# A change to a kernel

A Trainium2 kernel in Tile for eight cores. Each change is traced through the code before it is run; then its result is given, and at the end why.

## The reference

~~~python
import numpy as np
import jax
import jax.numpy as jnp
def _softmax(x, axis=-1):
    return jax.nn.softmax(x, axis=axis)
def _gelu(x):
    return jax.nn.gelu(x, approximate=True)
def _silu(x):
    return jax.nn.silu(x)
def _sigmoid(x):
    return jax.nn.sigmoid(x)
def _layernorm(x, axis=-1, eps=1e-05):
    m = jnp.mean(x, axis=axis, keepdims=True)
    v = jnp.var(x, axis=axis, keepdims=True)
    return (x - m) / jnp.sqrt(v + eps)
def _scatter_add(tgt, idx, src, axis=0):
    return tgt.at[idx].add(src)
def _segment_sum(src, seg, n):
    return jax.ops.segment_sum(src, seg, n)
kernel_name = 'mk_prb_d1_jaxref_r4_4d471f'
def setup_float32(seed: int=0):
    np.random.seed(seed)
    _w = jnp.asarray
    def _L0_attn_setup():
        import jax, jax.numpy as jnp
        import numpy as np
        B, T, D, N, R = (2, 512, 256, 16, 64)
        key = jax.random.key(0)
        ks = jax.random.split(key, 8)
        sc = 0.02
        return {'x': jax.random.normal(ks[0], (B, T, D), jnp.float32), 'W_in': jax.random.normal(ks[1], (2 * D, D), jnp.float32) * sc, 'conv_w': jax.random.normal(ks[2], (D, 3), jnp.float32) * sc, 'W_x': jax.random.normal(ks[3], (R + 2 * N, D), jnp.float32) * sc, 'W_dt': jax.random.normal(ks[4], (D, R), jnp.float32) * sc, 'b_dt': jnp.ones((D,), jnp.float32), 'A_log': jnp.full((D, N), -2.0, jnp.float32), 'D_param': jnp.ones((D,), jnp.float32), 'W_C': jax.random.normal(ks[5], (D, N), jnp.float32) * sc, 'W_out': jax.random.normal(ks[6], (D, D), jnp.float32) * sc}
    _L0_attn_in = _L0_attn_setup()
    def _L0_ffn_setup():
        import jax, jax.numpy as jnp
        import numpy as np
        B, C, D = (2, 512, 256)
        I = 512
        E, K = (8, 2)
        CF = 1.25
        key = jax.random.key(0)
        k1, k2, k3, k4 = jax.random.split(key, 4)
        scale = 0.02
        return {'hidden_states': jax.random.normal(k1, (B, C, D), jnp.float32), 'Wg': jax.random.normal(k2, (E, D), jnp.float32) * scale, 'W1': jax.random.normal(k3, (E, D, 2 * I), jnp.float32) * scale, 'W2': jax.random.normal(k4, (E, I, D), jnp.float32) * scale}
    _L0_ffn_in = _L0_ffn_setup()
    _d = {'L0_attn_x': _L0_attn_in['x'], 'L0_attn_W_in': _L0_attn_in['W_in'], 'L0_attn_conv_w': _L0_attn_in['conv_w'], 'L0_attn_W_x': _L0_attn_in['W_x'], 'L0_attn_W_dt': _L0_attn_in['W_dt'], 'L0_attn_b_dt': _L0_attn_in['b_dt'], 'L0_attn_A_log': _L0_attn_in['A_log'], 'L0_attn_D_param': _L0_attn_in['D_param'], 'L0_attn_W_C': _L0_attn_in['W_C'], 'L0_attn_W_out': _L0_attn_in['W_out'], 'L0_ffn_Wg': _L0_ffn_in['Wg'], 'L0_ffn_W1': _L0_ffn_in['W1'], 'L0_ffn_W2': _L0_ffn_in['W2']}
    _x0 = _d['L0_attn_x']
    _d['L0_attn_x'] = jax.random.normal(jax.random.fold_in(jax.random.key(0), 1), (1, 4096, 256), dtype=_x0.dtype)
    del _x0
    return _d
def reference_float32(L0_attn_x, L0_attn_W_in, L0_attn_conv_w, L0_attn_W_x, L0_attn_W_dt, L0_attn_b_dt, L0_attn_A_log, L0_attn_D_param, L0_attn_W_C, L0_attn_W_out, L0_ffn_Wg, L0_ffn_W1, L0_ffn_W2):
    def _L0_attn_ref(x, W_in, conv_w, W_x, W_dt, b_dt, A_log, D_param, W_C, W_out):
        import jax, jax.numpy as jnp
        import numpy as np
        B, T, D, N, R = (2, 512, 256, 16, 64)
        xz = jnp.einsum('btd,ed->bte', x, W_in)
        xc, z = jnp.split(xz, 2, axis=-1)
        xp = jnp.pad(xc, ((0, 0), (1, 1), (0, 0)))
        xconv = xp[:, :-2] * conv_w[:, 0] + xp[:, 1:-1] * conv_w[:, 1] + xp[:, 2:] * conv_w[:, 2]
        xs = jax.nn.silu(xconv)
        x_dbl = jnp.einsum('btd,ed->bte', xs, W_x)
        dt_param = x_dbl[..., :R]
        Bp = x_dbl[..., R:R + N]
        Cp = x_dbl[..., R + N:]
        dt = jax.nn.softplus(dt_param @ W_dt.T + b_dt) + 1e-05
        A_disc = jnp.exp(-jnp.exp(A_log)[None, None] * dt[..., None])
        Bx = Bp[:, :, None, :] * dt[..., None] * xs[..., None]
        C = Cp @ W_C.T
        def step(s, inp):
            A_t, Bx_t = inp
            s = A_t * s + Bx_t
            return (s, s.sum(-1))
        s0 = jnp.zeros((x.shape[0], D, N), x.dtype)
        _, ssum = jax.lax.scan(step, s0, (A_disc.transpose(1, 0, 2, 3), Bx.transpose(1, 0, 2, 3)))
        ssum = ssum.transpose(1, 0, 2)
        y = C * ssum + D_param * xs
        return jnp.einsum('btd,ed->bte', y, W_out) * jax.nn.silu(z)
    def _L0_ffn_ref(hidden_states, Wg, W1, W2):
        import jax, jax.numpy as jnp
        import numpy as np
        B, C, D = (2, 512, 256)
        I = 512
        E, K = (8, 2)
        CF = 1.25
        Bx, Cx, d = hidden_states.shape
        N = Bx * Cx
        cap = int(N * K * CF / E)
        x = hidden_states.reshape(N, d)
        logits = x @ Wg.T
        top_v, top_i = jax.lax.top_k(logits, K)
        gates = jax.nn.softmax(top_v, axis=-1)
        flat_e = top_i.reshape(N * K)
        gates_f = gates.reshape(N * K)
        tok = jnp.repeat(jnp.arange(N), K)
        onehot = jax.nn.one_hot(flat_e, E, dtype=jnp.int32)
        pos = jnp.cumsum(onehot, axis=0) - 1
        pos_f = jnp.take_along_axis(pos, flat_e[:, None], axis=1)[:, 0]
        keep = pos_f < cap
        pos_safe = jnp.where(keep, pos_f, cap)
        exp_batches = jnp.zeros((E, cap, d), x.dtype).at[flat_e, pos_safe].set(x[tok], mode='drop')
        h = jnp.einsum('ecd,edf->ecf', exp_batches, W1)
        inp, gate = jnp.split(h, 2, axis=-1)
        h = jax.nn.gelu(inp, approximate=False) * gate
        exp_out = jnp.einsum('eci,eid->ecd', h, W2)
        gathered = exp_out[flat_e, jnp.minimum(pos_safe, cap - 1)]
        contrib = jnp.where(keep, gates_f, 0.0)[:, None] * gathered
        out = jax.ops.segment_sum(contrib, tok, num_segments=N)
        return out.reshape(Bx, Cx, d)
    x = L0_attn_x
    xn = _layernorm(x, axis=-1)
    x = x + _L0_attn_ref(xn, L0_attn_W_in, L0_attn_conv_w, L0_attn_W_x, L0_attn_W_dt, L0_attn_b_dt, L0_attn_A_log, L0_attn_D_param, L0_attn_W_C, L0_attn_W_out) + _L0_ffn_ref(xn, L0_ffn_Wg, L0_ffn_W1, L0_ffn_W2)
    return x
_drawn_inputs = setup_float32
def setup_float32(seed=0):
    import zlib
    import numpy as np
    out = dict(_drawn_inputs(seed))
    spreads = {'L0_attn_b_dt': (1.0, 0.6), 'L0_attn_A_log': (-2.0, 0.6), 'L0_attn_D_param': (1.0, 0.6)}
    factors = {'L0_attn_W_in': 8.0,
     'L0_attn_conv_w': 8.0,
     'L0_attn_W_x': 8.0,
     'L0_attn_W_C': 8.0,
     'L0_attn_W_out': 8.0,
     'L0_ffn_Wg': 29.056,
     'L0_ffn_W1': 25.376,
     'L0_ffn_W2': 25.32}
    for name, (base, spread) in spreads.items():
        noise = np.random.default_rng([zlib.crc32(name.encode()), seed]).standard_normal(out[name].shape)
        drawn = base * np.exp(spread * noise) if base else spread * noise
        out[name] = jnp.asarray(drawn.astype(out[name].dtype))
    for name, factor in factors.items():
        out[name] = (out[name] * factor).astype(out[name].dtype)
    return out
def setup_inputs():
    return {k: jnp.asarray(v).astype(jnp.bfloat16) for k, v in setup_float32(0).items()}
def reference(**inputs):
    out = reference_float32(**{k: v.astype(jnp.float32) for k, v in inputs.items()})
    return jax.tree.map(lambda v: v.astype(jnp.bfloat16), out)
~~~

## The kernel

This version passes the check below.

~~~python
import math
from contextlib import ExitStack
import numpy as np
import ml_dtypes
import concourse.bass as bass
import concourse.tile as tile
from concourse import mybir
from concourse.expressions import smax, smin
AF = mybir.ActivationFunctionType
ALU = mybir.AluOpType
AX = mybir.AxisListType
BF = mybir.dt.bfloat16
F32 = mybir.dt.float32
G8 = [list(range(8))]
T, D, E, CAP = 4096, 256, 8, 1280
NK = 4
CHK = T // NK
LN_EPS = 1e-5
DT_EPS = 1e-5
UNITS = [(0, e) for e in range(E)] + [(1, e) for e in (3, 4, 5, 6, 7, 0, 1, 2)]
def input_shard_spec():
    return {}
def _tables(nc):
    bf = ml_dtypes.bfloat16
    ident = np.eye(128, dtype=np.float32)
    upper = np.triu(np.ones((128, 128), np.float32), 1)
    sel = np.zeros((128, 2, 32), np.float32)
    for p in range(128):
        for h in range(2):
            sel[p, h, h * 16 + p // 8] = 1.0
    cst = np.concatenate([ident, upper, sel.reshape(128, 64)], axis=1)
    percore = np.zeros((8, 8, 2), np.float32)
    for c in range(8):
        for p in range(8):
            side, k = divmod(p, 4)
            gone = (side == 0 and k == 0 and c == 0) or (side == 1 and k == 3 and c == 7)
            percore[c, p, 0] = 0.0 if gone else 1.0
            percore[c, p, 1] = 1.0 if p < c else 0.0
    return (nc.inline_tensor(cst.astype(bf), name="cst_tab"),
            nc.inline_tensor(percore, name="percore_tab"))
def kernel(tc, ins, outs):
    nc = tc.nc
    out = outs[0]
    x = ins["L0_attn_x"]
    cst_d, pc_d = _tables(nc)
    V, S, PE, PL = nc.vector, nc.scalar, nc.tensor, nc.gpsimd
    groups = [(0, 1), (1, 4)]
    du_d = [nc.dram_tensor(f"du_d{i}", [16, 4, b - a, 8, 128], BF) for i, (a, b) in enumerate(groups)]
    g_d = nc.dram_tensor("g_d", [8, NK, 128], BF)
    b_d = [nc.dram_tensor(f"b_d{i}", [16, b - a, 8, 128], BF) for i, (a, b) in enumerate(groups)]
    pid = nc.sync.partition_id()
    with ExitStack() as st:
        st.enter_context(tc.manual_schedule())
        cp = st.enter_context(tc.tile_pool(name="const", bufs=1))
        wk = st.enter_context(tc.tile_pool(name="work", bufs=2))
        ps = st.enter_context(tc.tile_pool(name="ps", bufs=2, space=bass.MemoryType.PSUM))
        ph = st.enter_context(tc.tile_pool(name="ph", bufs=1, space=bass.MemoryType.PSUM))
        pacc = st.enter_context(tc.tile_pool(name="pacc", bufs=1, space=bass.MemoryType.PSUM))
        def pst(shape, dt, name):
            return ps.tile(shape, dt, name=name, tag="ps")
        ab = [0]
        def pht(shape, dt, name):
            ab[0] ^= 1
            return ph.tile(shape, dt, name=name, tag=f"ph{ab[0]}")
        warm = cp.tile([128, 512], BF, name="warm")
        V.memset(warm[:], 0.0)
        S.preload_act_table_set("natural_log_exp_and_others")
        x2 = x[0]
        xt = cp.tile([128, NK, D], BF, name="xt")
        xr = x2.rearrange("(k r) d -> r k d", k=NK)
        nc.sync.dma_start(xt[:], xr[bass.ds(pid * 128, 128)])
        win = cp.tile([128, 4, D], BF, name="win")
        S.dma_start(win[:], ins["L0_attn_W_in"][:, :].rearrange("(a p) d -> p a d", p=128))
        cst = cp.tile([128, 320], BF, name="cst")
        PL.dma_start(cst[:], cst_d[:, :])
        ident = cst[:, 0:128]
        upper = cst[:, 128:256]
        sel = cst[:, 256:320].rearrange("p (h m) -> p h m", h=2)
        cw = cp.tile([128, 2, 3], BF, name="cw")
        S.dma_start(cw[:], ins["L0_attn_conv_w"][:, :].rearrange("(a p) d -> p a d", p=128))
        hal = cp.tile([8, D], BF, name="hal")
        pc = cp.tile([8, 2], F32, name="pc")
        nc.sync.dma_start(pc[:], pc_d[bass.ds(pid, 1)].rearrange("o p c -> (o p) c"))
        nc.sync.dma_start(hal[0:1], x2[bass.ds(smax(pid * 128 - 1, 0), 1)])
        nc.sync.dma_start(hal[1:4], x2[bass.ds(pid * 128 + CHK - 1, 2 * CHK + 1)][0:2 * CHK + 1:CHK])
        nc.sync.dma_start(hal[4:7], x2[bass.ds(pid * 128 + 128, 2 * CHK + 1)][0:2 * CHK + 1:CHK])
        nc.sync.dma_start(hal[7:8], x2[bass.ds(smin(pid * 128 + 128 + 3 * CHK, T - 1), 1)])
        wx = cp.tile([96, D], BF, name="wx")
        S.dma_start(wx[:], ins["L0_attn_W_x"][:, :])
        wg = cp.tile([8, D], BF, name="wg")
        nc.sync.dma_start(wg[:], ins["L0_ffn_Wg"][:, :])
        wdt = cp.tile([128, 2, 64], BF, name="wdt")
        PL.dma_start(wdt[:], ins["L0_attn_W_dt"][:, :].rearrange("(a p) d -> p a d", p=128))
        bdt = cp.tile([1, D], BF, name="bdt")
        PL.dma_start(bdt[:], ins["L0_attn_b_dt"][:][None])
        wc = cp.tile([128, 2, 128], BF, name="wc")
        PL.memset(wc[:], 0.0)
        PL.dma_start(wc[:, :, 96:112], ins["L0_attn_W_C"][:, :].rearrange("(a p) d -> p a d", p=128))
        alog = cp.tile([128, 2, 2], BF, name="alog")
        for h in range(2):
            for nh in range(2):
                nc.sync.dma_start(alog[:, h, nh:nh + 1],
                                  ins["L0_attn_A_log"][bass.ds(pid * 16 + h * 128, 16), nh * 8:nh * 8 + 8][:, :, None])
        dpr = cp.tile([128, 2], BF, name="dpr")
        PL.dma_start(dpr[:], ins["L0_attn_D_param"][:].rearrange("(a p) -> p a", p=128))
        wout = cp.tile([128, 2, D], BF, name="wout")
        PL.dma_start(wout[:], ins["L0_attn_W_out"][:, :].rearrange("(a p) d -> p a d", p=128))
        w1, w2 = {}, {}
        def load_expert(e, eng=nc.sync, part=None):
            if part != 1:
                w1[e] = wk.tile([128, 2, 1024], BF, name="w1", bufs=5)
                w2[e] = wk.tile([128, 4, D], BF, name="w2", bufs=5)
            if part != 1:
                eng.dma_start(w1[e][:], ins["L0_ffn_W1"][e].rearrange("(k p) f -> p k f", p=128))
            if part != 0:
                eng.dma_start(w2[e][:], ins["L0_ffn_W2"][e].rearrange("(k p) f -> p k f", p=128))
        load_expert(0)
        load_expert(1)
        ones = cp.tile([128, 512], BF, name="ones")
        PL.memset(ones[:], 1.0)
        cbias = cp.tile([128, 1], F32, name="cbias")
        V.memset(cbias[:], LN_EPS)
        mv = cp.tile([128, NK + 1, 2], F32, name="mv")
        V.memset(mv[:, 0], 1.0)
        wxT = cp.tile([128, 2, 112], BF, name="wxT")
        V.memset(wxT[:], 0.0)
        cwf = cp.tile([128, 2, 3], F32, name="cwf")
        V.tensor_copy(cwf[:], cw[:])
        dg = cp.tile([128, 2, 3, 128], BF, name="dg")
        for a in range(2):
            for j in range(3):
                V.tensor_scalar(dg[:, a, j], ident, cwf[:, a, j:j + 1], None, op0=ALU.mult)
        def transposes(src_views):
            pt = pst([128, 8, 128], BF, "pt")
            for q, v in enumerate(src_views):
                PE.transpose(pt[:, q], v, ident)
            return pt
        def spin(n):
            dum = pst([128, 512], F32, "dum")
            for _ in range(n):
                PE.matmul(dum[:], warm[:, 0:128], warm[:], start=True, stop=True)
        spin(8)
        wcT = cp.tile([128, 2, 2, 3, 128], BF, name="wcT")
        pws = []
        for dk in range(2):
            pw = pht([128, 2, 512], F32, "pw")
            for a in range(2):
                PE.matmul(pw[:, a, 0:384], win[:, a, dk * 128:dk * 128 + 128], dg[:, a].rearrange("p j e -> p (j e)"), start=True, stop=True)
            pws.append(pw)
        S.copy(wcT[:, 0].rearrange("p a j e -> p a (j e)"), pws[0][:, :, 0:384])
        wdT = cp.tile([64, 2, 128], BF, name="wdT")
        wgT = cp.tile([128, 2, 8], BF, name="wgT")
        stt = cp.tile([128, NK + 1, 6], F32, name="stt")
        lnv = cp.tile([128, NK + 1], F32, name="lnv")
        rstd = cp.tile([128, NK + 1], F32, name="rstd")
        xn = cp.tile([128, NK, D], BF, name="xn")
        hn = cp.tile([8, D], BF, name="hn")
        xnT = cp.tile([128, 2, NK, 132], BF, name="xnT")
        def stats(k):
            V.bn_stats(stt[:, k + 1], xt[:, k])
            V.bn_aggr(mv[:, k + 1], stt[:, k + 1])
        def norm(k):
            V.tensor_scalar(xn[:, k], xt[:, k], mv[:, k + 1, 0:1], rstd[:, k + 1:k + 2], op0=ALU.subtract, op1=ALU.mult)
        def rs(q0, q1):
            S.activation(lnv[:, q0:q1], mv[:, q0:q1, 1], AF.Ln, bias=cbias[:])
            S.activation(rstd[:, q0:q1], lnv[:, q0:q1], AF.Exp, scale=-0.5)
        xs = cp.tile([128, 2, 512], BF, name="xs")
        xd = cp.tile([112, 512], BF, name="xd")
        du = [cp.tile([128, 4, b - a, 128], BF, name=f"du{i}") for i, (a, b) in enumerate(groups)]
        xT = cp.tile([128, NK, 2, 128], BF, name="xT")
        wzT = cp.tile([128, 2, 2, 128], BF, name="wzT")
        woT = cp.tile([128, 2, 2, 128], BF, name="woT")
        wcpT = cp.tile([128, 2, 128], BF, name="wcpT")
        sz = cp.tile([128, NK, D], BF, name="sz")
        class Coll:
            def __init__(self, stream, outs_):
                self.ctx = tc.collective(replica_groups=G8, shared_outs=outs_, sems=1, stream=stream)
                self.cc = self.ctx.__enter__()
                self.outs, self.n = outs_, 0
            def send(self, o, i, **kw):
                self.n += self.cc.remote_dma_broadcast_einops(o, i, remote_sem=self.cc.sems[0], **kw)
            def done(self):
                self.cc.wait_inc(self.cc.sems[0], self.n, acquire=self.outs)
                self.ctx.__exit__(None, None, None)
        def conv(g, part=None, pcv=None):
            k0, k1 = groups[g]
            w = (k1 - k0) * 128
            if pcv is None:
                pcv = pht([128, 2, 512], F32, "pcv")
            for a in (range(2) if part is None else (part,)):
                i = 0
                for j in range(3):
                    for dk in range(2):
                        PE.matmul(pcv[:, a, 0:w], wcT[:, dk, a, j], xnT[:, dk, k0:k1, 1 + j:129 + j], start=(i == 0), stop=(i == 5))
                        i += 1
            if part != 0:
                S.activation(xs[:, :, k0 * 128:k1 * 128], pcv[:, :, 0:w], AF.Silu)
            return pcv
        pds = {}
        def xdbl(g):
            k0, k1 = groups[g]
            cs, w = slice(k0 * 128, k1 * 128), (k1 - k0) * 128
            pxd = pst([112, 512], F32, "pxd")
            for a in range(2):
                PE.matmul(pxd[:, 0:w], wxT[:, a], xs[:, a, cs], start=(a == 0), stop=(a == 1))
            V.tensor_copy(xd[:, cs], pxd[:, 0:w])
            pd = pht([128, 2, 512], F32, "pd")
            for a in range(2):
                PE.matmul(pd[:, a, 0:w], bdt[:, a * 128:a * 128 + 128], ones[0:1, 0:w], start=True, stop=False)
                PE.matmul(pd[:, a, 0:w], wdT[:, a], xd[0:64, cs], start=False, stop=True)
            pds[g] = pd
        def dtu(g, part):
            k0, k1 = groups[g]
            cs, w = slice(k0 * 128, k1 * 128), (k1 - k0) * 128
            duf = du[g][:].rearrange("p q k t -> p q (k t)")
            if part == 0:
                pds[g] = (pds[g], wk.tile([128, 2, 384], F32, name="sp", bufs=1))
                S.activation(pds[g][1][:, :, 0:w], pds[g][0][:, :, 0:w], AF.Softplus)
                return
            sp = pds[g][1]
            V.tensor_scalar(duf[:, 0:2], sp[:, :, 0:w], DT_EPS, None, op0=ALU.add)
            V.tensor_tensor(duf[:, 2:4], duf[:, 0:2], xs[:, :, cs], op=ALU.mult)
        def fw(g, cc):
            k0, k1 = groups[g]
            cc.send(b_d[g][:], xd[64:80, k0 * 128:k1 * 128].rearrange("p (k t) -> p k t", k=k1 - k0), repeat="R n k t -> S n k R t")
            cc.send(du_d[g][:], du[g][:], rearrange="R (S a) q k t -> S a q k R t")
            cc.done()
        ld = {}
        def big(name):
            return wk.tile([128, 2, CHK], BF, name=name)
        def c_load(k):
            g = 0 if k < 1 else 1
            kk = k - groups[g][0]
            dtb, ub, bb = big("dtb"), big("ub"), big("bb")
            for nh in range(2):
                nc.sync.dma_start(dtb[:, nh], du_d[g][:, nh, kk].rearrange("a r t -> a (r t)")[:, None].to_broadcast([16, 8, CHK]))
                nc.sync.dma_start(bb[:, nh], b_d[g][nh * 8:nh * 8 + 8, kk].rearrange("n r t -> n (r t)")[None].to_broadcast([16, 8, CHK]))
                nc.sync.dma_start(ub[:, nh], du_d[g][:, 2 + nh, kk].rearrange("a r t -> a (r t)")[:, None].to_broadcast([16, 8, CHK]))
            ld[k] = (dtb, ub, bb)
        stats(0)
        early = pacc.tile([128, 8, 128], BF, name="early", tag="b1")
        for k in range(NK):
            for dk in range(2):
                PE.transpose(early[:, 2 * k + dk], xt[:, k, dk * 128:dk * 128 + 128], ident)
        pw_ = pst([128, 8, 128], BF, "pw_")
        for a in range(2):
            PE.transpose(pw_[:, a, 0:96], wx[:, a * 128:a * 128 + 128], ident[0:96, 0:96])
            PE.transpose(pw_[0:64, 2 + a], wdt[:, a], ident)
        late = pacc.tile([128, 8, 128], BF, name="late", tag="b0")
        for dk in range(2):
            for a in range(2):
                PE.transpose(late[:, 2 * dk + a], win[:, 2 + a, dk * 128:dk * 128 + 128], ident)
                PE.transpose(late[:, 4 + 2 * dk + a], wout[:, a, dk * 128:dk * 128 + 128], ident)
        spin(5)
        stats(1)
        stats(2)
        V.tensor_scalar(hal[:], hal[:], pc[:, 0:1], None, op0=ALU.mult)
        V.bn_stats(stt[0:8, 0], hal[:])
        V.bn_aggr(mv[0:8, 0], stt[0:8, 0])
        rs(0, 2)
        S.copy(wcT[:, 1].rearrange("p a j e -> p a (j e)"), pws[1][:, :, 0:384])
        stats(3)
        rs(2, 5)
        S.copy(wxT[:, :, 0:80], pw_[:, 0:2, 0:80])
        S.copy(wxT[:, :, 96:112], pw_[:, 0:2, 80:96])
        S.copy(wdT[:], pw_[0:64, 2:4])
        S.preload_act_table_set("silu_and_others")
        norm(0)
        V.tensor_scalar(hn[:], hal[:], mv[0:8, 0, 0:1], rstd[0:8, 0:1], op0=ALU.subtract, op1=ALU.mult)
        pxn = pht([128, 8, 128], BF, "pxn")
        for dk in range(2):
            PE.transpose(pxn[:, dk], xn[:, 0, dk * 128:dk * 128 + 128], ident)
            PE.transpose(pxn[:, 2 + dk, 0:8], hn[:, dk * 128:dk * 128 + 128], ident[0:8, 0:8])
        spin(2)
        V.tensor_copy(xnT[:, :, 0, 2:130], pxn[:, 0:2])
        V.tensor_copy(xnT[:, :, :, 1], pxn[:, 2:4, 0:4])
        V.tensor_copy(xnT[:, :, :, 130], pxn[:, 2:4, 4:8])
        cfw = Coll("fw", [du_d[0][:], b_d[0][:]])
        for k in range(1, NK):
            norm(k)
        V.tensor_copy(wzT[:].rearrange("p a b d -> p (a b) d"), late[:, 0:4])
        V.tensor_copy(woT[:].rearrange("p a b d -> p (a b) d"), late[:, 4:8])
        conv(0)
        pt = transposes([xn[:, k, dk * 128:dk * 128 + 128] for dk in range(2) for k in range(1, NK)])
        spin(2)
        S.preload_act_table_set("softplus")
        xdbl(0)
        V.tensor_copy(xnT[:, :, 1:NK, 2:130], pt[:, 0:6].rearrange("p (a k) t -> p a k t", a=2))
        V.tensor_copy(xT[:].rearrange("p k a t -> p (k a) t"), early[:])
        dtu(0, 0)
        S.preload_act_table_set("silu_and_others")
        dtu(0, 1)
        fw(0, cfw)
        c_load(0)
        pw_ = pst([128, 4, 128], BF, "pw_")
        for a in range(2):
            PE.transpose(pw_[:, a, 0:8], wg[:, a * 128:a * 128 + 128], ident[0:8, 0:8])
            PE.transpose(pw_[:, 2 + a], wc[:, a], ident)
        V.tensor_copy(wgT[:], pw_[:, 0:2, 0:8])
        V.tensor_copy(wcpT[:], pw_[:, 2:4])
        pcv = conv(1, 0)
        lps = pst([128, NK + 1, 8], F32, "lps")
        for k in range(NK):
            for dk in range(2):
                PE.matmul(lps[:, k], xT[:, k, dk], wgT[:, dk], start=(dk == 0), stop=(dk == 1))
        for dk in range(2):
            PE.matmul(lps[:, NK], ones[:, 0:128], wgT[:, dk], start=(dk == 0), stop=(dk == 1))
        conv(1, 1, pcv)
        sw = cp.tile([128, 8], F32, name="sw")
        lg = cp.tile([128, NK, 8], F32, name="lg")
        tmp = cp.tile([128, NK, 8], F32, name="tmp")
        sh = [128, NK, 8]
        V.tensor_copy(sw[:], lps[:, NK])
        V.tensor_tensor(tmp[:], sw[:, None, :].to_broadcast(sh), mv[:, 1:NK + 1, 0:1].to_broadcast(sh), op=ALU.mult)
        V.tensor_tensor(lg[:], lps[:, 0:NK], tmp[:], op=ALU.subtract)
        V.tensor_tensor(lg[:], lg[:], rstd[:, 1:NK + 1, None].to_broadcast(sh), op=ALU.mult)
        top = cp.tile([128, NK, 8], F32, name="top")
        for k in range(NK):
            V.max(top[:, k], lg[:, k])
        mask = cp.tile([128, NK, 8], BF, name="mask")
        V.tensor_tensor(mask[:], lg[:], top[:, :, 1:2].to_broadcast(sh), op=ALU.is_ge)
        cps = pst([1, 32], F32, "cps")
        PE.matmul(cps[:], ones[:, 0:1], mask[:].rearrange("p k e -> p (k e)"), start=True, stop=True)
        ex = cp.tile([128, NK, 8], F32, name="ex")
        V.tensor_tensor(ex[:], lg[:], top[:, :, 0:1].to_broadcast(sh), op=ALU.subtract)
        V.tensor_tensor(tmp[:, :, 0], top[:, :, 1], top[:, :, 0], op=ALU.subtract)
        V.scalar_tensor_tensor(ex[:], ex[:], 2.0, tmp[:, :, 0:1].to_broadcast(sh), op0=ALU.mult, op1=ALU.subtract)
        S.activation(ex[:], ex[:], AF.Tanh, scale=0.5)
        cnt = cp.tile([1, 32], BF, name="cnt")
        V.tensor_copy(cnt[:], cps[:])
        cnts = cp.tile([8, NK, 8], BF, name="cnts")
        cc = Coll("cnt", [cnts[:]])
        cc.send(cnts[:].rearrange("r k e -> r (k e)"), cnt[:], repeat="R p f -> S (R p) f")
        cc.done()
        load_expert(2, PL)
        load_expert(3, PL)
        for q in range(2):
            pz = pst([128, 2, 256], F32, "pz") if q else pht([128, 2, 256], F32, "pz")
            for k in range(2):
                for dk in range(2):
                    PE.matmul(pz[:, k], xnT[:, dk, 2 * q + k, 2:130], wzT[:, dk].rearrange("p a e -> p (a e)"), start=(dk == 0), stop=(dk == 1))
            S.activation(sz[:, 2 * q:2 * q + 2], pz[:], AF.Silu)
        S.preload_act_table_set("softplus")
        cfw = Coll("fw", [du_d[1][:], b_d[1][:]])
        xdbl(1)
        dtu(1, 0)
        S.preload_act_table_set("exp_and_others")
        sc = cp.tile([128, 2, 2], F32, name="sc")
        S.activation(sc[:], alog[:], AF.Exp)
        S.mul(sc[:], sc[:], -1.0)
        dpf = cp.tile([128, 2], F32, name="dpf")
        V.tensor_copy(dpf[:], dpr[:])
        cm = cp.tile([128, 2, 512], BF, name="cm")
        dxs = cp.tile([128, 2, 512], BF, name="dxs")
        for a in range(2):
            V.tensor_scalar(dxs[:, a], xs[:, a], dpf[:, a:a + 1], None, op0=ALU.mult)
        acc = cp.tile([8, NK, 8], F32, name="acc")
        preb = cp.tile([8, NK, 8], BF, name="preb")
        acf = cp.tile([8, NK, 8], BF, name="acf")
        acl = cp.tile([8, NK, 8], BF, name="acl")
        keep = cp.tile([128, NK, 8], F32, name="keep")
        gt = cp.tile([128, NK, 8], BF, name="gt")
        gT = cp.tile([8, NK, 128], BF, name="gT")
        gb = [cp.tile([128, 8, 256], BF, name=f"gb{q}") for q in range(2)]
        esel = cp.tile([8, 2, 128], BF, name="esel")
        gp = {}
        def gate_a():
            V.tensor_scalar(ex[:], ex[:], 0.5, 0.5, op0=ALU.mult, op1=ALU.add)
            V.tensor_tensor(ex[:], ex[:], mask[:], op=ALU.mult)
            V.memset(acc[:, 0], 0.0)
            for k in range(1, NK):
                V.tensor_tensor(acc[:, k], acc[:, k - 1], cnts[:, k - 1], op=ALU.add)
            V.tensor_scalar(preb[:], cnts[:], pc[:, 1:2], None, op0=ALU.mult)
            V.tensor_copy(acf[:], acc[:])
            V.tensor_tensor(acl[:], acc[:], acf[:], op=ALU.subtract)
            pps = pst([128, 32], F32, "pps")
            PE.matmul(pps[:], upper, mask[:].rearrange("p k e -> p (k e)"), start=True, stop=False)
            for i, t_ in enumerate((preb, acf, acl)):
                PE.matmul(pps[:], ones[0:8, 0:128], t_[:].rearrange("p k e -> p (k e)"), start=False, stop=(i == 2))
            gp["pps"] = pps
            V.tensor_copy(esel[:], ident[0:8, 0:2, None].to_broadcast([8, 2, 128]))
        def gate_b():
            V.tensor_scalar(keep[:].rearrange("p k e -> p (k e)"), gp["pps"][:], float(CAP), None, op0=ALU.is_lt)
            V.tensor_tensor(gt[:], ex[:], keep[:], op=ALU.mult)
            gps = pst([8, NK, 128], BF, "gps")
            for k in range(NK):
                PE.transpose(gps[:, k], gt[:, k], ident)
            gp["gps"] = gps
        def gb_load(q):
            nc.sync.dma_start(gb[q][:], g_d[:, 2 * q:2 * q + 2].rearrange("e k t -> e (k t)")[None].to_broadcast([128, 8, 256]))
        def gate_c():
            V.tensor_copy(gT[:], gp["gps"][:])
            nc.sync.dma_start(g_d[:], gT[:])
            gb_load(0)
        oacc = [pacc.tile([128, 2, D], F32, name=f"oacc{q}", tag=f"b{q}") for q in range(2)]
        for q in range(2):
            PE.matmul(oacc[q][:], ident, xt[:, 2 * q:2 * q + 2], start=True, stop=False, skip_group_check=True)
        hins, hhs, xgs, pjs, pgs = {}, {}, {}, {}, {}
        NU = len(UNITS)
        def u_inp(u):
            q, e = UNITS[u]
            hins[u] = wk.tile([128, 4, 256], BF, name="hin", bufs=6)
            pi = ph.tile([128, 4, 256], F32, name="pi", tag="ph1" if u == 1 else "ph0")
            for f in range(4):
                for dk in range(2):
                    PE.matmul(pi[:, f], w1[e][:, dk, f * 128:f * 128 + 128], xnT[:, dk, 2 * q:2 * q + 2, 2:130], start=(dk == 0), stop=(dk == 1))
            S.activation(hins[u][:], pi[:], AF.Gelu)
        def u_pg(u):
            q, e = UNITS[u]
            pgs[u] = pst([128, 2, 128], F32, "pg")
            PE.matmul(pgs[u][:], esel[:, e], gT[:, 2 * q:2 * q + 2], start=True, stop=True)
        def u_xg(u):
            q, e = UNITS[u]
            sh_ = [128, 2, 2, 128]
            xg = wk.tile(sh_, BF, name="xg", bufs=3)
            xgs[u] = xg
            if u in pgs:
                V.tensor_tensor(xg[:], xnT[:, :, 2 * q:2 * q + 2, 2:130], pgs.pop(u)[:, None].to_broadcast(sh_), op=ALU.mult)
            else:
                g = gb[q][:, None, e].rearrange("p o (k t) -> p o k t", k=2)
                PL.tensor_tensor(xg[:], xnT[:, :, 2 * q:2 * q + 2, 2:130], g.to_broadcast(sh_), op=ALU.mult)
        def u_gate(u):
            q, e = UNITS[u]
            pjs[u] = ph.tile([128, 4, 256], F32, name="pj", tag="ph1")
            xg = xgs.pop(u)
            for f in range(4):
                for dk in range(2):
                    PE.matmul(pjs[u][:, f], w1[e][:, dk, 512 + f * 128:640 + f * 128], xg[:, dk], start=(dk == 0), stop=(dk == 1))
        def u_mul(u):
            hhs[u] = wk.tile([128, 4, 256], BF, name="hh", bufs=3)
            V.tensor_tensor(hhs[u][:], pjs.pop(u)[:], hins.pop(u)[:], op=ALU.mult)
        def u_out(u):
            q, e = UNITS[u]
            for k in range(2):
                for f in range(4):
                    PE.matmul(oacc[q][:, k], hhs[u][:, f, k * 128:k * 128 + 128], w2[e][:, f], start=False, stop=False, skip_group_check=True)
        sprev, ats, bxs = {}, {}, {}
        def c_exp(k, i0=0, i1=4):
            for i in range(i0, i1):
                h, nh = divmod(i, 2)
                at = wk.tile([128, CHK], F32, name="at", bufs=8)
                S.activation(at[:], ld[k][0][:, h], AF.Exp, scale=sc[:, h, nh:nh + 1])
                ats[k, i] = at
        def c_bx(n):
            k, i = divmod(n, 4)
            h, nh = divmod(i, 2)
            bx = wk.tile([128, CHK], BF, name="bx", bufs=5)
            (V if n < 2 else PL).tensor_tensor(bx[:], ld[k][1][:, h], ld[k][2][:, nh], op=ALU.mult)
            bxs[k, i] = bx
        def c_scan(k, i):
            s = wk.tile([128, CHK], BF, name=f"s{i}")
            init = sprev[k - 1, i][:, CHK - 1:CHK] if k else 0.0
            V.tensor_tensor_scan(s[:], ats[k, i][:], bxs[k, i][:], init, op0=ALU.mult, op1=ALU.add)
            sprev[k, i] = s
        srs, pos = {}, {}
        sums = {}
        def c_pe(k, i):
            if i == 0:
                sums[k] = [pst([32, 512], F32, "pss") for _ in range(2)]
            for q in range(2):
                o = sums[k][q][:]
                PE.matmul(o, sel[:, i // 2], sprev[k, i][:, q * 512:q * 512 + 512], start=(i == 0), stop=(i == 3))
        def c_sum(k):
            ss = wk.tile([32, 8, 128], BF, name="ss")
            for q in range(2):
                o = sums[k][q][:]
                S.copy(ss[:, 4 * q:4 * q + 4].rearrange("p r t -> p (r t)"), o)
            sr = cp.tile([128, 2, 128], BF, name=f"sr{k}")
            cb = Coll("bw", [sr[:]])
            cb.send(sr[:], ss[:], rearrange="R (h a) S t -> S (R a) h t", sizes={"h": 2})
            cb.done()
            srs[k] = sr
        def c_fin(k):
            y = wk.tile([128, 2, 128], BF, name="y")
            kt = slice(k * 128, k * 128 + 128)
            V.tensor_tensor(y[:], srs[k][:], cm[:, :, kt], op=ALU.mult)
            V.tensor_tensor(y[:], y[:], dxs[:, :, kt], op=ALU.add)
            pos[k] = pst([128, 256], F32, "po")
            for a in range(2):
                PE.matmul(pos[k][:], y[:, a], woT[:, a].rearrange("p a e -> p (a e)"), start=(a == 0), stop=(a == 1))
        def c_res(k):
            res = wk.tile([128, 256], F32, name="res")
            V.tensor_tensor(res[:], pos.pop(k)[:], sz[:, k], op=ALU.mult)
            return res
        ob = cp.tile([128, NK, D], BF, name="ob")
        def outp(k, res, tag):
            V.tensor_tensor(ob[:, k], oacc[k // 2][:, k % 2], res[:], op=ALU.add)
            og = wk.tile([128, 8, D], BF, name="og", tag=tag)
            co = Coll("out", [og[:]])
            co.send(og[:], ob[:, k], repeat="R p f -> S p R f")
            co.done()
            nc.sync.dma_start(out[0, k * CHK:(k + 1) * CHK].rearrange("(r p) d -> p r d", p=128), og[:])
        def cmat(a):
            pC = pst([128, 512], F32, "pC")
            PE.matmul(pC[:], wcpT[96:112, a], xd[96:112], start=True, stop=True, tile_position=(96, 0))
            S.copy(cm[:, a], pC[:])
        nb = [0]
        nu = [0]
        reload_ = {0: 5, 1: 6, 2: 7, 8: 0, 9: 1, 10: 2}
        early_in = {3: (5,), 4: (7,), 7: (9,), 8: (11,), 11: (13,)}
        late_in = {0: (4,), 3: (6,), 4: (8,), 7: (10,), 8: (12,), 11: (14,), 12: (15,)}
        def mult(k=None, fin=None):
            u = nu[0]
            nu[0] += 1
            if fin is not None:
                c_fin(fin)
            u_mul(u)
            if u + 1 < NU:
                u_gate(u + 1)
            for v in early_in.get(u, ()):
                u_inp(v)
            if u in (4, 8):
                c_exp(u // 4 + 1)
            if k is not None:
                sums_of(k)
            u_out(u)
            if u in reload_:
                load_expert(reload_[u])
            for v in late_in.get(u, ()):
                u_inp(v)
            if u + 2 < NU:
                u_xg(u + 2)
        def bx(n=1):
            for _ in range(n):
                if nb[0] < 16:
                    c_bx(nb[0])
                    nb[0] += 1
        def sums_of(k):
            for i in range(4):
                c_pe(k, i)
            c_sum(k)
        def e_blk(*ki):
            for k, i in ki:
                c_exp(k, i, i + 1)
        rss = {}
        c_exp(0, 0, 3)
        gate_a()
        gate_b()
        bx(2)
        gate_c()
        dtu(1, 1)
        fw(1, cfw)
        load_expert(4, part=0)
        c_load(1)
        load_expert(4, part=1)
        gb_load(1)
        u_inp(0)
        c_scan(0, 0)
        u_pg(0)
        u_inp(1)
        spin(10)
        u_xg(0)
        u_pg(1)
        u_inp(2)
        u_gate(0)
        u_inp(3)
        bx(2)
        c_scan(0, 1)
        e_blk((0, 3), (1, 0), (1, 1), (1, 2), (1, 3))
        cmat(0)
        cmat(1)
        u_xg(1)
        mult()
        c_scan(0, 2)
        bx()
        mult()
        c_scan(0, 3)
        bx()
        mult()
        c_load(2)
        c_scan(1, 0)
        bx()
        mult(k=0)
        c_scan(1, 1)
        bx()
        mult()
        c_scan(1, 2)
        bx()
        mult()
        c_scan(1, 3)
        bx()
        c_load(3)
        mult(fin=0)
        c_scan(2, 0)
        bx()
        rss[0] = c_res(0)
        mult(k=1)
        c_scan(2, 1)
        bx()
        mult()
        c_scan(2, 2)
        bx()
        mult()
        outp(0, rss[0], "og")
        c_scan(2, 3)
        bx()
        mult(fin=1)
        c_scan(3, 0)
        outp(1, c_res(1), "og")
        bx(2)
        mult(k=2)
        c_scan(3, 1)
        c_scan(3, 2)
        mult()
        c_scan(3, 3)
        mult(fin=2, k=3)
        rss[2] = c_res(2)
        mult()
        mult()
        c_fin(3)
        outp(2, rss[2], "og")
        outp(3, c_res(3), "og")
~~~

## The check

Each version is built for the chip and then run in the instruction-level simulator with its race detector on. The run must end, and the outputs must be finite and agree with the reference within bounds. A version can fail by a data race, a semaphore race, a deadlock, NaN or inf, wrong values, a read of memory that it has not written, or a refusal by the build. The simulator fills memory that was never written with NaN and refuses most reads of bytes that still belong to an earlier tile. Tile gives a tile its slot at its first write; tiles of one tag take their slots in the order in which the code first writes them, while other ready work may be reordered; a deadlock over slots is found when the kernel is built.

## Change 1, to the kernel above

~~~diff
--- before.py
+++ after.py
@@ -452,14 +452,19 @@
             init = sprev[k - 1, i][:, CHK - 1:CHK] if k else 0.0
             V.tensor_tensor_scan(s[:], ats[k, i][:], bxs[k, i][:], init, op0=ALU.mult, op1=ALU.add)
             sprev[k, i] = s
+            if i == 3:
+                c_add(k, 1)
         srs, pos = {}, {}
-        sums = {}
-        def c_pe(k, i):
-            if i == 0:
-                sums[k] = [pst([32, 512], F32, "pss") for _ in range(2)]
-            for q in range(2):
-                o = sums[k][q][:]
-                PE.matmul(o, sel[:, i // 2], sprev[k, i][:, q * 512:q * 512 + 512], start=(i == 0), stop=(i == 3))
+        sums, sas = {}, {}
+        def c_add(k, h):
+            sa = sprev[k, 2 * h]
+            V.tensor_tensor(sa[:], sprev[k, 2 * h][:], sprev[k, 2 * h + 1][:], op=ALU.add)
+            sas[k, h] = sa
+        def c_pe(k):
+            sums[k] = [pst([32, 512], F32, "pss") for _ in range(2)]
+            for h in range(2):
+                for q in range(2):
+                    PE.matmul(sums[k][q][:], sel[:, h], sas[k, h][:, q * 512:q * 512 + 512], start=(h == 0), stop=(h == 1))
         def c_sum(k):
             ss = wk.tile([32, 8, 128], BF, name="ss")
             for q in range(2):
@@ -507,6 +512,8 @@
             u_mul(u)
             if u + 1 < NU:
                 u_gate(u + 1)
+            if u + 2 < NU:
+                u_xg(u + 2)
             for v in early_in.get(u, ()):
                 u_inp(v)
             if u in (4, 8):
@@ -518,16 +525,13 @@
                 load_expert(reload_[u])
             for v in late_in.get(u, ()):
                 u_inp(v)
-            if u + 2 < NU:
-                u_xg(u + 2)
         def bx(n=1):
             for _ in range(n):
                 if nb[0] < 16:
                     c_bx(nb[0])
                     nb[0] += 1
         def sums_of(k):
-            for i in range(4):
-                c_pe(k, i)
+            c_pe(k)
             c_sum(k)
         def e_blk(*ki):
             for k, i in ki:
@@ -564,6 +568,7 @@
         c_scan(0, 2)
         bx()
         mult()
+        c_add(0, 0)
         c_scan(0, 3)
         bx()
         mult()
@@ -577,30 +582,33 @@
         c_scan(1, 2)
         bx()
         mult()
+        c_add(1, 0)
         c_scan(1, 3)
         bx()
         c_load(3)
         mult(fin=0)
         c_scan(2, 0)
         bx()
+        mult(k=1)
         rss[0] = c_res(0)
-        mult(k=1)
         c_scan(2, 1)
         bx()
         mult()
         c_scan(2, 2)
         bx()
         mult()
+        c_add(2, 0)
         outp(0, rss[0], "og")
         c_scan(2, 3)
         bx()
         mult(fin=1)
         c_scan(3, 0)
-        outp(1, c_res(1), "og")
         bx(2)
         mult(k=2)
+        outp(1, c_res(1), "og")
         c_scan(3, 1)
         c_scan(3, 2)
+        c_add(3, 0)
         mult()
         c_scan(3, 3)
         mult(fin=2, k=3)
~~~

### Trace

1. The diff, hunk by hunk.
 - `c_scan`: at `i == 3` it now calls `c_add(k, 1)`.
 - New `c_add(k, h)`: VectorE adds `sprev[k, 2 * h + 1]` into `sprev[k, 2 * h]`, in place, tags `s0`/`s2`, [128, 1024] bf16. `sas` names the result.
 - `c_pe(k)`: four matmuls per k instead of eight, two `pss` tiles, tag `ps`.
 - `mult`: `u_xg(u + 2)` moves from the end to just after `u_gate`, tag `xg`, GpSimd queue.
 - `sums_of` calls `c_pe(k)` once.
 - Script: `c_add(k, 0)` comes before `c_scan(k, 3)` for k = 0, 1, 2 and after `c_scan(3, 2)` for k = 3. `c_res(0)` moves behind `mult(k=1)`, and `outp(1, c_res(1), "og")` behind `mult(k=2)`.

2. Names and call order. `c_add` is defined after `c_scan` but before any call, so the closure resolves. `sas[0, 0]` is set by `c_add(0, 0)`, after `c_scan(0, 0)` and `c_scan(0, 1)`. `sas[0, 1]` is set inside `c_scan(0, 3)`, after `sprev[k, i] = s`. `mult(k=0)` follows. For k = 3, `c_add(3, 0)` follows `c_scan(3, 1)`, `c_add(3, 1)` sits in `c_scan(3, 3)`, and `mult(fin=2, k=3)` follows. Each read of `sas` comes after its write.

3. Are the operands legal? `V.tensor_tensor(sa[:], ..., op=ALU.add)` has two SBUF inputs, both starting at partition 0, and an SBUF bf16 output of the same shape. The in-place output matches in0 element by element, so there is no shifted overlap; a two-source op has no two-port split mode either. In `c_pe`, `sel[:, h]` is [128, 32] and the moving operand is 512 columns, so each output [32, 512] fp32 fills one bank exactly. Legal.

4. Does `c_pe` form the right sum? Before, i = 0 and 1 both used `sel[:, 0]`, and i = 2 and 3 used `sel[:, 1]`. Adding the pair first and multiplying once is the same sum apart from one bf16 rounding. Each `pss` bank starts with `start=(h == 0)`, and h = 1 adds. The two groups q = 0 and 1 lie in different tiles, hence different banks. The current chunk's sum is equivalent, provided the state tiles themselves are right.

5. Who else reads the tile that `c_add` overwrites? `c_scan` has `init = sprev[k - 1, i][:, CHK - 1:CHK] if k else 0.0`. The carry into chunk k is column 1023 of the previous chunk's state tile. The script for k = 0 and 1 is:
 - `c_scan(0, 0)` writes tile s0 slot 0; `c_scan(0, 1)` writes s1; `c_scan(0, 2)` writes s2.
 - `c_add(0, 0)` sets s0 := s0 + s1 over all 1024 columns, column 1023 included.
 - `c_scan(0, 3)` writes s3, then `c_add(0, 1)` sets s2 := s2 + s3.
 - `c_scan(1, 0)` then takes `init` from `sprev[0, 0][:, 1023]`, which now holds s0 + s1.
 `sprev[0, 0]` is still the same tile object, since `sa = sprev[k, 2 * h]` makes no new tile. The dependency is tracked and ordered in program order, so the scan reads the sum on every schedule.

6. The remaining carries. `c_scan(1, 1)` reads `sprev[0, 1]`, untouched. `c_scan(1, 2)` reads `sprev[0, 2]`, overwritten by `c_add(0, 1)`. `c_scan(1, 3)` reads s3, untouched. For k = 2, `c_add(1, 0)` precedes `c_scan(2, 0)` and `c_add(1, 1)` precedes `c_scan(2, 2)`; k = 3 repeats this after `c_add(2, 0)` and `c_add(2, 1)`. So at all three chunk boundaries the states n = 0..7 of every channel start from state n plus state n + 8 of that channel.

7. How large is the error? A decay factor is exp(-exp(A_log) * dt). With `'L0_attn_A_log': (-2.0, 0.6)` the typical exp(A_log) is about 0.135, and dt is about 1.3, giving a factor near 0.84 per token. A draw one spread up in magnitude has A_log near -3.6, exp about 0.026 and a memory of some 30 tokens; two spreads up gives A_log near -6.6 and a memory of several hundred tokens. These slow states are also the largest, and they dominate `ssum`. A foreign state of equal scale enters half the states at tokens 1024, 2048 and 3072.

8. Is that hidden by other terms? W_in, conv_w, W_x, W_C and W_out are scaled by 8, so C is of order 0.6 and `ssum` of several units, against `dxs` of a few tenths. The scan term dominates y, and y goes through W_out and `sz` into the output. Rows after each boundary therefore move by a sizeable share of their value. Nothing becomes infinite: the factors stay below 1.

9. The moved `c_res(0)` and the tag `ps` (two slots). `c_fin(0)` in `mult(fin=0)` holds one slot as `po`. `mult(k=1)` then wants two `pss` tiles before `c_res(0)` releases `po`. Can this lock? On VectorE, `c_res(0)` has before it only `u_mul(7)` and scan work, none of which needs `sums[1]`; `u_mul(7)` waits for `u_gate(7)`, issued on TensorE in the preceding `mult`. So `c_res(0)` can run while TensorE waits for the slot. `outp(1, c_res(1), "og")` after `mult(k=2)` is alike: `c_res(1)` depends on `c_fin(1)` and `sz`. The unchanged `mult(fin=2, k=3)` followed by `rss[2] = c_res(2)` has that same holding order. No cycle appears.

10. The moved `u_xg(u + 2)`. At trip u = 0 it writes xg 2 while xg 1 has just been read by `u_gate(1)`; three slots suffice. At u = 7 it writes xg 9, whose slot was xg 6's, read by `u_gate(6)` in trip 5. At u = 13 it writes xg 15, and at 14 the guard `u + 2 < NU` stops it. Gates come from `gb[q]`, loaded before. GpSimd only sees `xg` ahead of later work; no circular need arises.

11. Slots of the state tiles. `s0` has two: `c_scan(2, 0)` reuses chunk 0's, read by `c_pe(0)` in `mult(k=0)` earlier. `c_scan(3, 0)` reuses chunk 1's, read in `mult(k=1)`. The new in-place writes are tracked accessors and lie ahead of these.

12. Weighing: one fault, certain on every schedule. The pair sum is written over the tile whose last column seeds the next chunk's scan. Results stay finite and ordered. The forecast is a build and a run that end, with an output that departs from the reference in the tokens after each 1024-token boundary, beyond what bf16 rounding would explain. The check's bounds are not printed, which leaves a small doubt.

Verdict before the run: it gives wrong values (chance of passing: 5 in 100).

### Result

The version gave wrong values.

~~~text
AssertionError: relative error 2.519230e-02 > 2e-2
assert 0.02519230374038763 < 0.02
~~~

## Trying a fix

Steps 5 and 6 already found this fault. The message's 2.519230e-02 against 2e-2 is its size. `c_add` overwrites column 1023 of `sprev[k, 0]` and `sprev[k, 2]`. A copy of that column beforehand needs far less SBUF than separate [128, 1024] sum tiles.

~~~diff
--- before.py
+++ after.py
@@ -450,5 +450,10 @@
         def c_scan(k, i):
             s = wk.tile([128, CHK], BF, name=f"s{i}")
-            init = sprev[k - 1, i][:, CHK - 1:CHK] if k else 0.0
+            if k == 0:
+                init = 0.0
+            elif i % 2:
+                init = sprev[k - 1, i][:, CHK - 1:CHK]
+            else:
+                init = cys[k - 1, i // 2][:]
             V.tensor_tensor_scan(s[:], ats[k, i][:], bxs[k, i][:], init, op0=ALU.mult, op1=ALU.add)
             sprev[k, i] = s
@@ -456,7 +461,10 @@
                 c_add(k, 1)
         srs, pos = {}, {}
-        sums, sas = {}, {}
+        sums, sas, cys = {}, {}, {}
         def c_add(k, h):
             sa = sprev[k, 2 * h]
+            cy = wk.tile([128, 1], BF, name=f"cy{h}")
+            V.tensor_copy(cy[:], sa[:, CHK - 1:CHK])
+            cys[k, h] = cy
             V.tensor_tensor(sa[:], sprev[k, 2 * h][:], sprev[k, 2 * h + 1][:], op=ALU.add)
             sas[k, h] = sa
~~~

The copy stands before the in-place add on VectorE, so scans 0 and 2 of the next chunk start from the pure bf16 state; scans 1 and 3 read tiles never overwritten. Two tags of two [128, 1] slots cost little SBUF, and each slot's previous reader is an earlier VectorE scan, so no cycle arises. What remains is the bf16 rounding of the pair sum, which could use up margin below 2e-2, but should be small. Chance of passing: 88 in 100.

The patched version passed the check.

The pass confirms that scans 0 and 2 take the right carry from a saved column (simulated, not run on a chip). It cures the fault. The pair sum, four matmuls and moved calls stay, at the price of eight small VectorE copies. The two for k = 3 have no reader. One phrase is wrong: "is its size". The message gives the output's whole relative error, and rounding has a share in it.

## Why change 1 failed

A scan that runs in chunks keeps its state in the last column of the previous chunk's tile, so the value of that column must be read by the next chunk, or saved, before the tile is overwritten. The rule comes from the `init` line. Before the change nothing wrote `sprev` between the two scans. A chip would be harmed too: the code itself computes the wrong recurrence (not run).

The trace in hindsight. Step 5 decided it, and step 6, which lists the affected states correctly, holds as well.

The counts hold on recount: `c_res(0)` follows trip 7, `u_gate(7)` is issued in trip 6, and xg 9 takes the slot of xg 6.

Steps 7 and 8 rest on estimates of size: "The scan term dominates y" is a guess that nothing printed settles. The error passes the limit by about a quarter, so step 12's doubt about unprinted bounds was fair. The message now gives the bound. The patched version keeps the moved `c_res`, `outp` and `u_xg`, so the pass agrees with steps 9 and 10, which found no lock in them. It also keeps the bf16 rounding of the pair sum that step 4 allowed for.

To carry over. When a change turns a sum into an in-place add on a scan's state tile, check whether a later chunk's `init` still reads that tile under its old name. The rule comes from the code: a carry must be read or saved before its tile is overwritten, or the sum must go elsewhere.
